# A change to a kernel

A Trainium2 kernel in raw Bass. Each change is traced through the code before it is run; then its result is given, and at the end why.

## The inputs

From the reference program:

~~~python
kernel_name = 'mk_seq_postln_d1_jaxref_r2_ef2616'
_drawn_inputs = setup_inputs
def setup_inputs(seed: int=0):
    np.random.seed(seed)
    _w = jnp.asarray
    def _L0_attn_setup():
        import jax, jax.numpy as jnp
        import numpy as np
        B, N, D = (4, 2048, 512)
        H, M = (16, 128)
        DH = D // H
        def _feature_map(t, omega):
            t_omega = jnp.einsum('bhnd,dm->bhnm', t, omega)
            norm_sq = 0.5 * jnp.sum(t * t, axis=-1, keepdims=True)
            return jnp.exp(t_omega - norm_sq)
        key = jax.random.key(seed)
        ks = jax.random.split(key, 6)
        x = jax.random.normal(ks[0], (B, N, D), dtype=jnp.float32)
        Wqkv = jax.random.normal(ks[1], (D, 3 * D), dtype=jnp.float32) * 0.02
        bqkv = jnp.zeros((3 * D,), dtype=jnp.float32)
        Wout = jax.random.normal(ks[2], (D, D), dtype=jnp.float32) * 0.02
        bout = jnp.zeros((D,), dtype=jnp.float32)
        omega = jax.random.normal(ks[3], (DH, M), dtype=jnp.float32)
        return {'x': x, 'Wqkv': Wqkv, 'bqkv': bqkv, 'Wout': Wout, 'bout': bout, 'omega': omega}
    _L0_attn_in = _L0_attn_setup()
    def _L0_ffn_setup():
        import jax, jax.numpy as jnp
        import numpy as np
        R = 64
        key = jax.random.key(seed)
        k1, k2, k3 = jax.random.split(key, 3)
        B, S, D_IN, D_OUT = (8, 2048, 512, 512)
        x = jax.random.normal(k1, (B, S, D_IN), dtype=jnp.float32)
        weight = jax.random.normal(k2, (D_OUT, D_IN), dtype=jnp.float32) * (1.0 / np.sqrt(D_IN))
        disha = jax.random.normal(k3, (R, D_OUT), dtype=jnp.float32) * 0.01
        return {'x': x, 'weight': weight, 'disha': disha}
    _L0_ffn_in = _L0_ffn_setup()
    _d = {'L0_attn_x': _L0_attn_in['x'], 'L0_attn_Wqkv': _L0_attn_in['Wqkv'], 'L0_attn_bqkv': _L0_attn_in['bqkv'], 'L0_attn_Wout': _L0_attn_in['Wout'], 'L0_attn_bout': _L0_attn_in['bout'], 'L0_attn_omega': _L0_attn_in['omega'], 'L0_ffn_weight': _L0_ffn_in['weight'], 'L0_ffn_disha': _L0_ffn_in['disha']}
    _x0 = _d['L0_attn_x']
    _d['L0_attn_x'] = jax.random.normal(jax.random.fold_in(jax.random.key(seed), 1), (8, 2048, 512), dtype=_x0.dtype)
    del _x0
    return _d
def setup_inputs(seed=0):
    import zlib
    import numpy as np
    out = dict(_drawn_inputs(seed))
    spreads = {'L0_attn_bqkv': (0.0, 0.1), 'L0_attn_bout': (0.0, 0.1)}
    factors = {}
    for name, (base, spread) in spreads.items():
        noise = np.random.default_rng([zlib.crc32(name.encode()), seed]).standard_normal(out[name].shape)
        drawn = base * np.exp(spread * noise) if base else spread * noise
        out[name] = jnp.asarray(drawn.astype(out[name].dtype))
    for name, factor in factors.items():
        out[name] = (out[name] * factor).astype(out[name].dtype)
    return out
~~~

## The kernel

This version passes the check below. Parts that the changes do not touch are left out, as marked.

~~~python
from contextlib import ExitStack
import concourse.bass as bass
from concourse import mybir
F32 = mybir.dt.float32
F16 = mybir.dt.float16
BF16 = mybir.dt.bfloat16
ALU = mybir.AluOpType
ACT = mybir.ActivationFunctionType
B, N, D = 8, 2048, 512
H, M = 16, 128
DH = D // H
P = 128
CHUNK = 512
CPB = N // CHUNK
TPC = CHUNK // P
KB = D // P
G = D // P
HPG = H // G
HALF = CHUNK // 2
W1 = DH + 1
WS = 16.0
NORM_MIN = -60000.0
STACK = 98
NORM_STEP = P // H
MOVES = 16 * (3 * HPG + 2)
LN_EPS = 1e-5
DEN_EPS = 1e-6
ORDER = """
KP0. KF7' KP0 QN' KF8' KV6' Z0' FF1'. KV7' FF1' AT2' KF9' KV8' KP1. NM6' KP1 KF10' NM7' WO2'. KV9'
WO2' AT3' QF0 KF11' KP2. Y2' KV10' Z1' KP2 QP0. KF12' KV11' QF1 QP0 WO3'. KV12' QF2 KF13' WO3' YT2'
KP3. KF14' QF3 KP3 KV13' QF4 KF15' QP1. KV14' Y3' QF5 KN QF6 QP1 FF2'. QF7 KV15' FF2' KFIN' VP0.
YT3' Z2' VP0 NM0 FF3'. FF3' NM1 VP1. AT0 NM2 VP1 QF8 Z3' KF0 NM3 QP2. QP2 KF1 WO0. KV0 QF9 WO0 KF2
VP2. AT1 KV1 QF10 Y0 VP2 KF3 QF11 WO1. QF12 YT0 KV2 QF13 WO1 QF14 QP3. KF4 QF15 XS QP3 KV3 Y1 VP3.
VP3 KV4 FF0. KF5 NM4 FF0 YT1 KV5 KF6 NM5
"""
ORDER_FIRST = """
KP0. KF4' KP0 KV3' KF5' KP1. KFIN' KV4' KF6' KP1 KV5' KF7' KP2. KV6' KF8' KP2 KV7' KF9' KP3. KV8' KF10'
# ... lines 38 to 40 left out
ORDER_K = """
KP0. KF4' KP0 KV3' KF5' KP1. KV4' KF6' KP1 KV5' KF7' KP2. KV6' KF8' KV7' KF9' KP2 KV8' KF10' KP3. KV9' KF11'
KV10' KF12' KP3 KV11' KF13' KV12' KF14' VP0. KV13' KF15' KV14' KN VP0 KV15' VP1. VP1 VP2. VP2 XS KF0
VP3. KF1 KV0 VP3 KF2 KV1 KF3 KV2
"""
ORDER_LAST = """
QN' FF1'. AT2' KF7' NM6' FF1' KV6' KF8' KV7' KF9' Z0' WO2'. KV8' NM7' KF10' KV9' WO2' AT3' KF11' Z1'
QP0. KV10' KF12' QP0 KV11' KV12' Y2' QF0 KF13' KF14' WO3'. YT2' KV13' WO3' QP1. KF15' KV14' QF1 QP1
QF2 Y3' FF2'. YT3' KV15' QF3 KFIN' FF2' QF4 QP2. QF5 QP2 QF6 QF7 Z2' QP3. NM0 QP3 NM1 FF3'. AT0 FF3'
NM2 QF8 NM3 WO0. Z3' QF9 WO0 AT1 QF10 QF11 WO1. Y0 QF12 WO1 QF13 YT0 QF14 QF15 FF0. Y1 FF0 NM4 YT1
NM5
"""
def pieces(text):
    out = []
    for word in text.split():
        kind = word.rstrip(".'0123456789")
        index = int(word[len(kind):].rstrip(".'") or 0)
        halved = kind in ("KP", "VP", "QP", "WO", "FF")
        out.append((kind, index, "first" if word.endswith(".") else "last" if halved else "all",
                    int("'" in word)))
    return out
def later(order, kinds):
    keyed = [(n + kinds.get(p[0], 0) + (0.5 if p[0] in kinds else 0), p) for n, p in enumerate(order)]
    return [p for _, p in sorted(keyed, key=lambda x: x[0])]
PE_ORDERS = [pieces(text) for text in (ORDER_FIRST, ORDER, ORDER_LAST, ORDER_K)]
ENDED = [[p for p in order if p[2] != "first"] for order in PE_ORDERS]
DVE_LAGS = {"AT": 1, "FF": 1, "KF": 1, "KP": 1, "QF": 1, "QN": 2, "QP": 1, "VP": 1, "WO": 2, "YT": 2, "Z": 1}
DVE_ORDERS = [later(order, DVE_LAGS) for order in ENDED]
SP_ORDERS = 4 * [pieces("""
XT NRQ' ST0' ST1' STK LX1 LX0 NRK ST2' ST3' LX3 LX2 STQ
""")]
A_KINDS = ("KP", "VP", "KN", "KF", "KV", "KFIN", "XS", "XT", "STK", "NRK")
Q_KINDS = ("QP", "QN", "STQ", "NRQ")
def build(nc, xt, x, wqkv, bqk, bv, wout, bout, omega, wffn, disha, out):
    ctx = ExitStack()
    with ctx:
        def sb(name, shape, dt):
            return ctx.enter_context(nc.sbuf_tensor(name, shape, dt))
        def ps(name):
            return ctx.enter_context(nc.psum_tensor(name, [P, 512], F32))
        def sem(name):
            return ctx.enter_context(nc.semaphore(name))
        wqkv_hi, wqkv_lo = (sb(f"wqkv_{s}", [P, KB, 3 * D], F16) for s in ("hi", "lo"))
        wout_hi, wout_lo = (sb(f"wout_{s}", [P, KB, D], F16) for s in ("hi", "lo"))
        wffn_hi, wffn_lo = (sb(f"wffn_{s}", [P, KB, D], F16) for s in ("hi", "lo"))
        xt_f = sb("xt_f", [P, KB, CHUNK], F32)
        xt_hi, xt_lo = (sb(f"xt_{s}", [P, CPB, KB, CHUNK], F16) for s in ("hi", "lo"))
# ... lines 88 to 91 left out
        squares = {s: sb(f"squares_{s}", [P, G, CHUNK], F32) for s in "kq"}
# ... lines 93 to 101 left out
        attn = sb("attn", [P, D], F32)
        at_hi, at_lo = (sb(f"at_{s}", [P, KB, P], F16) for s in ("hi", "lo"))
        yt_hi, yt_lo = (sb(f"yt_{s}", [P, 2, KB, P], F16) for s in ("hi", "lo"))
        rows = sb("rows", [P, TPC, D], F32)
        stats = sb("stats", [P, 2, 6], F32)
        mean_var = sb("mean_var", [P, 2, 2, 2], F32)
        rstd = sb("rstd", [P, 2, 2], F32)
        minus_half = sb("minus_half", [P, 1], F32)
        bias_qk = sb("bias_qk", [P, 2 * G], F32)
        bias_qk16 = sb("bias_qk16", [P, 2 * G], F32)
# ... lines 112 to 114 left out
        omega_s = sb("omega_s", [P, M], F16)
        norm_w = sb("norm_w", [P, 32], F32)
        ident = sb("ident", [P, P], F32)
        w_stage = q_feat[:, :, :].rearrange("p h n -> p (h n)").rearrange("p (s n) -> p s n", s=2)
        w_place = [w_stage[:, 0, 0:3 * D], w_stage[:, 1, 0:3 * D]] + \
            [squares[s][:, :, :].rearrange("p g n -> p (g n)")[:, 0:3 * D] for s in "kq"] + \
            [w_stage[:, 0, :], w_stage[:, 1, :]]
        kv_f = squares["k"][:, :, :].rearrange("p g n -> p (g n)")[:, 0:H * W1].rearrange(
# ... lines 123 to 125 left out
        kv_ps = [ps("kv_ps0"), ps("kv_ps1")]
        bank_a, bank_kf = ps("bank_a"), ps("bank_kf")
        bank_qf, bank_nm = ps("bank_qf"), ps("bank_nm")
        bank_x, bank_y = ps("bank_x"), ps("bank_y")
        def bank_of(b, c, kind, i):
            if kind in ("KP", "VP", "KN"):
                if isinstance(b, int) and b == 0:
                    return bank_x if kind == "KN" and shared(b, c) else bank_a if kind == "KN" else bank_y if i % 2 else bank_a
                return bank_a
            return bank_y if kind in ("WO", "FF") else bank_x
        def heads(bank):
            return bank[:, 0:8 * W1].rearrange("p (h w) -> p h w", w=W1)
        SETUP_JOBS = KB + 2
        names = """const_loaded w_hi w_ready pool_const dve_const setup kp_done vp_done kn_done kf_done kv_done
            k_hi k_sq k_lo v_hi_done v_lo_done kn_hi kn_lo k_exp kfl kfin fin_a fin_b fin_c k_stacked
            qp_done qn_done qf_done nm_done at_done wo_done yt_done ff_done q_hi q_sq q_lo qn_hi qn_lo
            q_exp qfl q_stacked den_done rec_done normed at_hi_done at_lo_done yt_hi_done yt_lo_done
            xb_done r1_done st1 ag1 var1 rstd1 y_done r2_done st2 ag2 var2 rstd2 z_done
            xt_loaded xt_hi_done xt_lo_done dve_waited sp_waited""".split()
        S = {n: sem(n) for n in names}
        w_loaded = [sem(f"w_loaded{n}") for n in range(SETUP_JOBS)]
        x_loaded = [sem(f"x_loaded{t}") for t in range(TPC)]
        stored = [sem(f"stored{t}") for t in range(TPC)]
        def wait(eng, name, value):
            if not isinstance(value, int) or value > 0:
                eng.wait_ge(S[name] if isinstance(name, str) else name, value)
        def chunk_of(b, c, kind, back=0):
            first = 0 if kind in A_KINDS else CPB - 1 if kind in Q_KINDS else CPB
            return CPB * b + c - back - first
        def runs(b, c, kind, back=0):
            return not isinstance(b, int) or 0 <= chunk_of(b, c, kind, back) < B * CPB
        def order_at(b, c):
            if not isinstance(b, int):
                return 1
            return 3 if b < 0 or b == 0 and c < CPB - 1 else 0 if b == 0 else 2 if b >= B else 1
        def shared(b, c):
            return order_at(b, c) == 3
        def slots(eng, orders, step):
            def slot(b, c):
                for kind, i, what, back in orders[order_at(b, c)]:
                    if runs(b, c, kind, back) and (kind != "KFIN" or (c - back) % CPB == CPB - 1):
                        step(b, c - back, kind, i, what)
            def iteration(b):
                for c in range(CPB):
                    slot(b, c)
            for b in range(B + 1):
                iteration(b)
            slot(B, CPB)
        block = ctx.enter_context(nc.Block())
        @block.sync
        def _(sp):
            def load_xt(k):
                sp.dma_start(xt_f[:, :, :], xt[k, :, :, :]).then_inc(S["xt_loaded"], 16)
# ... lines 179 to 193 left out
            def carry():
                sp.sem_inc(S["sp_waited"], 1)
            def load_x(b, c, t, n):
                tile = TPC * n + t
                wait(sp, stored[t], 16 * n)
                carry()
                sp.dma_start(rows[:, t, :], x[tile if isinstance(b, int) else sp.snap(tile), :, :]
                             ).then_inc(x_loaded[t], 16)
            def store(b, c, t, n):
                tile = TPC * n + t
                wait(sp, "z_done", tile + 1)
                carry()
                sp.dma_start(out[tile if isinstance(b, int) else sp.snap(tile), :, :], rows[:, t, :]
                             ).then_inc(stored[t], 16)
            def stack_up(s, n, name):
                def rows_of(row, t):
                    for j in range(HPG):
                        sp.dma_start(stack[s][DH * row:DH * (row + 1), :, j, :],
                                     t[DH * j:DH * (j + 1), :, :]).then_inc(S[name], 16)
# ... lines 213 to 219 left out
            def stack_norms(s, n, name):
                wait(sp, f"{s}n_lo", n + 1)
                for r in range(2):
                    sp.dma_start(stack[s][96 + r:97 + r, :, :, :].rearrange("p g j n -> p (g j) n"),
                                 half_norm[0:P:NORM_STEP, r, :]).then_inc(S[name], 16)
            def step(b, c, kind, i, what):
                kA, j, jq = 4 * b + c, 4 * b - 4 + c, 4 * b - 3 + c
                if kind == "XT":
                    n = (kA + 1) % (B * CPB)
                    n = n if isinstance(b, int) else sp.snap(n)
                    wait(sp, "xt_lo_done", kA + 1)
                    carry()
                    load_xt(n)
                elif kind == "STK":
                    stack_up("k", kA, "k_stacked")
                elif kind == "NRK":
                    stack_norms("k", kA, "k_stacked")
                elif kind == "STQ":
                    stack_up("q", jq, "q_stacked")
                elif kind == "NRQ":
                    stack_norms("q", jq, "q_stacked")
                elif kind == "LX":
                    load_x(b, c, i, j)
                elif kind == "ST":
                    store(b, c, i, j)
            slots(sp, SP_ORDERS, step)
            for t in range(TPC):
                sp.wait_ge(stored[t], 16 * B * CPB)
            sp.wait_ge(S["xt_loaded"], 16 * (B * CPB + 1))
        @block.tensor
        def _(pe):
            pe.wait_ge(S["setup"], 1)
            pe.wait_ge(S["pool_const"], 2)
            FREED = {"KP": ("k_lo", 4), "VP": ("v_lo_done", 4), "KN": ("kn_lo", 1), "QP": ("q_lo", 4),
                     "QN": ("qn_lo", 1), "AT": ("at_lo_done", 4), "YT": ("yt_lo_done", 4),
                     "WO": ("r1_done", 4), "FF": ("r2_done", 4)}
            def bank_free(b, c, kind, i):
                bank = bank_of(b, c, kind, i)
                order = ENDED[order_at(b, c)]
                at = next(n for n, p in enumerate(order) if p[:2] == (kind, i))
                there, order = c + order[at][3], order[:at]
                while not isinstance(b, int) and there > -CPB or isinstance(b, int) and CPB * b + there >= 0:
                    for k, n, _, back in reversed(order):
                        where = b + there // CPB if isinstance(b, int) else b
                        if k in FREED and bank_of(where, there % CPB, k, n) is bank and runs(b, there, k, back):
                            name, per = FREED[k]
                            wait(pe, name, per * chunk_of(b, there, k, back) + n + 1)
                            return
                    there -= 1
                    order = ENDED[order_at(b + there // CPB if isinstance(b, int) else b, there % CPB)]
            def twelve(bank, parts, what, done):
                at = [(kb, s, m) for kb in range(KB) for s, m in (("hi", "hi"), ("lo", "hi"), ("hi", "lo"))]
                for n in (range(0, 6) if what == "first" else range(6, 12)):
                    lhs, rhs = parts(*at[n])
                    last = nc.tensor.matmul(bank[:, :], lhs, rhs, start=n == 0, stop=n == 11)
                if what == "last":
                    last.then_inc(S[done], 1)
            w3, xt_p = {"hi": wqkv_hi, "lo": wqkv_lo}, {"hi": xt_hi, "lo": xt_lo}
            at_p, wo_p = {"hi": at_hi, "lo": at_lo}, {"hi": wout_hi, "lo": wout_lo}
            yt_p, wf_p = [{"hi": yt_hi[:, u, :, :], "lo": yt_lo[:, u, :, :]} for u in range(2)], {"hi": wffn_hi, "lo": wffn_lo}
            def norms(bank, done):
                for g in range(G):
                    last = nc.tensor.matmul(bank[32 * g:32 * (g + 1), :],
                                            norm_w[:, :], squares[done[0]][:, g, :], start=True, stop=True,
                                            skip_group_check=True)
                last.then_inc(S[done], 1)
            def step(b, c, kind, i, what):
# ... lines 287 to 303 left out
                elif kind == "KF":
                    t, g = i // G, i % G
                    if i == 0:
                        wait(pe, "k_stacked", MOVES * (kA + 1))
                    wait(pe, "k_exp", 16 * kA + i)
                    for jj in range(HPG):
                        last = nc.tensor.matmul(bank_kf[:, M * jj:M * (jj + 1)],
                                                stack["k"][0:STACK, g, jj, P * t:P * (t + 1)],
                                                omega_s[0:STACK, :], start=True, stop=True)
                    last.then_inc(S["kf_done"], 1)
                elif kind == "KV":
                    t, g = i // G, i % G
                    if g == 0:
                        wait(pe, "v_lo_done", TPC * kA + t + 1)
                    if i == 0 and c == 0:
                        wait(pe, "kfin", b)
                    wait(pe, "kfl", 16 * kA + i + 1)
                    for jj in range(HPG):
                        h = HPG * g + jj
# ... lines 323 to 342 left out
                elif kind == "QN":
                    wait(pe, "q_sq", G * (jq + 1))
                    bank_free(b, c, kind, i)
                    norms(bank_of(b, c, kind, i), "qn_done")
                elif kind == "QF":
                    half, pair = i // 8, i % 8
                    if i == 0:
                        wait(pe, "q_stacked", MOVES * (j + 1))
                    wait(pe, "q_exp", 16 * j + i)
                    for e in range(2):
                        hh = 2 * pair + e
                        last = nc.tensor.matmul(bank_qf[:, HALF * e:HALF * (e + 1)], omega_s[0:STACK, :],
                                                stack["q"][0:STACK, hh % G, hh // G,
                                                           HALF * half:HALF * (half + 1)],
                                                start=True, stop=True)
                    last.then_inc(S["qf_done"], 1)
                elif kind == "NM":
                    t, u = i // 2, i % 2
                    wait(pe, "qfl", 16 * j + 8 * (t // 2 + 1))
                    if i == 0:
                        wait(pe, "kfin", b)
                    wait(pe, "normed", 8 * j + i)
                    for hl in range(8):
                        h = 8 * u + hl
                        hh = G * (h % HPG) + h // HPG
                        pos = slice(P * (t % 2), P * (t % 2 + 1))
                        o = bank_nm[:, W1 * hl:W1 * (hl + 1)]
                        nc.tensor.matmul(o, q_feat_hi[:, hh, pos], kv_hi[:, h, :], start=True, stop=False)
                        nc.tensor.matmul(o, q_feat_hi[:, hh, pos], kv_lo[:, h, :], start=False, stop=False)
                        last = nc.tensor.matmul(o, q_feat_lo[:, hh, pos], kv_hi[:, h, :], start=False,
                                                stop=True)
                    last.then_inc(S["nm_done"], 1)
                elif kind in ("AT", "YT"):
                    if kind == "AT":
                        wait(pe, "normed", 8 * j + 2 * i + 2)
                    else:
                        wait(pe, "y_done", TPC * j + i + 1)
                    bank_free(b, c, kind, i)
                    src = attn[:, :] if kind == "AT" else rows[:, i, :]
                    for kb in range(KB):
                        last = nc.tensor.transpose(bank_x[:, P * kb:P * (kb + 1)],
                                                   src[:, P * kb:P * (kb + 1)], ident[:, :])
                    last.then_inc(S["at_done" if kind == "AT" else "yt_done"], 1)
                elif kind in ("WO", "FF"):
                    if what == "first":
                        wait(pe, "at_lo_done" if kind == "WO" else "yt_lo_done", TPC * j + i + 1)
                        bank_free(b, c, kind, i)
                    l, r = (at_p, wo_p) if kind == "WO" else (yt_p[i % 2], wf_p)
# ... lines 391 to 394 left out
        def _(act):
# ... lines 396 to 403 left out
            def square(s, bank, i, first_bias):
                m = first_bias + i
                nc.scalar.activation(squares[s][:, i, :], bank[:, :], ACT.Square,
                                     bias=bias_qk[:, m:m + 1], scale=1.0 / WS).then_inc(S[f"{s}_sq"], 1)
            def step(b, c, kind, i, what):
                kA, j, jq = 4 * b + c, 4 * b - 4 + c, 4 * b - 3 + c
                if kind == "KP":
                    project("k", bank_of(b, c, kind, i), kA, i, G)
                    if i == 0:
                        wait(act, "kn_done", kA)
                        if c == 1:
                            wait(act, "kfin", b)
                    square("k", bank_of(b, c, kind, i), i, G)
                elif kind == "QP":
                    project("q", bank_x, jq, i, 0)
                    if i == 0:
                        wait(act, "qn_done", jq)
                    square("q", bank_x, i, 0)
                elif kind == "VP":
                    wait(act, "vp_done", TPC * kA + i + 1)
                    if i == 0:
                        wait(act, "kv_done", 16 * kA)
                    nc.scalar.activation(v_hi[:, i, :, 0:DH],
                                         bank_of(b, c, kind, i)[:, :].rearrange("p (h d) -> p h d", d=DH),
                                         ACT.Copy).then_inc(S["v_hi_done"], 1)
                elif kind == "KF":
                    wait(act, "kf_done", 16 * kA + i + 1)
                    wait(act, "kv_done", 16 * kA + i - 1)
                    nc.scalar.activation(k_feat[:, i % 2, :], bank_kf[:, :], ACT.Exp,
                                         scale=1.0 / WS).then_inc(S["k_exp"], 1)
                elif kind == "QF":
                    wait(act, "qf_done", 16 * j + i + 1)
                    if isinstance(b, int) and j == 0 and i == 0:
                        wait(act, "w_ready", SETUP_JOBS)
                    if i % 8 == 0:
                        wait(act, "nm_done", 8 * j + i // 2)
                    pair = i % 8
                    nc.scalar.activation(q_feat[:, 2 * pair:2 * pair + 2, :],
                                         bank_qf[:, :].rearrange("p (e n) -> p e n", e=2), ACT.Exp,
                                         scale=1.0 / WS).then_inc(S["q_exp"], 1)
                elif kind == "AT":
                    wait(act, "at_done", TPC * j + i + 1)
                    wait(act, "wo_done", TPC * j + i)
                    nc.scalar.activation(at_hi[:, :, :], bank_x[:, :].rearrange("p (k n) -> p k n", k=KB),
                                         ACT.Copy).then_inc(S["at_hi_done"], 1)
                elif kind == "YT":
                    wait(act, "yt_done", TPC * j + i + 1)
                    wait(act, "ff_done", TPC * j + i - 1)
                    nc.scalar.activation(yt_hi[:, i % 2, :, :], bank_x[:, :].rearrange("p (k n) -> p k n", k=KB),
                                         ACT.Copy).then_inc(S["yt_hi_done"], 1)
            slots(act, ENDED, step)
        @block.vector
        def _(dve):
# ... lines 457 to 464 left out
            def split_x(slot, k):
                wait(dve, "xt_loaded", 16 * (k + 1))
                v.tensor_copy(xt_hi[:, slot, :, :], xt_f[:, :, :]).then_inc(S["xt_hi_done"], 1)
            def split_w(n, hi, lo):
                v.tensor_scalar(hi, w_place[n], WS, None, ALU.mult).then_inc(S["w_hi"], 1)
                dve.wait_ge(S["w_hi"], n + 1)
                v.scalar_tensor_tensor(out=lo, in0=w_place[n], scalar=WS, in1=hi, op0=ALU.mult,
                                       op1=ALU.subtract).then_inc(S["w_ready"], 1)
# ... lines 473 to 478 left out
            v.tensor_copy(omega_s[0:96, :], omega_f[0:96, :]).then_inc(S["dve_const"], 1)
            v.tensor_scalar(bias_qk16[:, :], bias_qk[:, :], WS, None, ALU.mult).then_inc(S["dve_const"], 1)
            v.tensor_scalar(bias_v16[:, :], bias_v16[:, :], WS, None, ALU.mult).then_inc(S["dve_const"], 1)
            dve.wait_ge(S["dve_const"], 11)
            v.tensor_tensor(omega_s[64:96, :], omega_f[64:96, :], omega_s[64:96, :],
                            ALU.subtract).then_inc(S["dve_const"], 1)
            dve.wait_ge(S["dve_const"], 12)
            dve.wait_ge(S["w_ready"], KB)
            v.memset(den[:, :, :], 1.0).then_inc(S["setup"], 1)
            for n, hi, lo in ((KB, wout_hi, wout_lo), (KB + 1, wffn_hi, wffn_lo)):
                dve.wait_ge(w_loaded[n], 16)
                if n == KB + 1:
                    for kb in range(KB):
                        at = w_place[n][:, D * kb:D * (kb + 1)]
                        v.tensor_tensor(at, at, attn[:, :], ALU.add).then_inc(S["dve_const"], 1)
                    dve.wait_ge(S["dve_const"], 12 + KB)
                split_w(n, *(w[:, :, :].rearrange("p k n -> p (k n)") for w in (hi, lo)))
            def stats_of(src, ln, u, before, value, s_name, a_name, v_name, n):
                dve.wait_ge(before, value)
                v.bn_stats(stats[:, ln, :], src).then_inc(S[s_name], 1)
                dve.wait_ge(S[s_name], n)
                dve.sem_inc(S["dve_waited"], 1)
                v.bn_aggr(mean_var[:, ln, u, :], stats[:, ln, :]).then_inc(S[a_name], 1)
                dve.wait_ge(S[a_name], n)
                v.tensor_scalar(mean_var[:, ln, u, 1:2], mean_var[:, ln, u, 1:2], LN_EPS, None,
                                ALU.add).then_inc(S[v_name], 1)
            def t_low(s, bank, n, i, first_bias):
                wait(dve, f"{s}_sq", G * n + i + 1)
                if i == 0:
                    wait(dve, f"{s}_stacked", MOVES * n)
                m = first_bias + i
                v.scalar_tensor_tensor(out=t_lo[s][:, i, :], in0=bank[:, :], scalar=bias_qk16[:, m:m + 1],
                                       in1=t_hi[s][:, i, :], op0=ALU.add,
                                       op1=ALU.subtract).then_inc(S[f"{s}_lo"], 1)
            def norm_parts(s, bank, n, k_moved, q_moved):
                wait(dve, f"{s}n_done", n + 1)
                wait(dve, "k_stacked", MOVES * k_moved)
# ... lines 516 to 522 left out
            def step(b, c, kind, i, what):
# ... lines 524 to 553 left out
                elif kind == "KFIN":
# ... lines 555 to 567 left out
                    for uu in range(2):
                        dst = kv_f[:, 8 * uu:8 * uu + 8, 0:DH]
                        v.tensor_tensor(dst, heads(kv_ps[uu])[:, :, 0:DH], dst, ALU.add).then_inc(S["fin_b"], 1)
                    wait(dve, "fin_b", 2 * done + 2)
                    v.tensor_copy(kv_hi[:, :, :], kv_f[:, :, :]).then_inc(S["fin_c"], 1)
                    wait(dve, "fin_c", done + 1)
                    v.tensor_tensor(kv_lo[:, :, :], kv_f[:, :, :], kv_hi[:, :, :],
                                    ALU.subtract).then_inc(S["kfin"], 1)
                elif kind == "NM":
                    t, uu = i // 2, i % 2
                    m = 8 * j + i + 1
                    wait(dve, "nm_done", m)
                    src = heads(bank_nm)
                    v.tensor_scalar(den[:, 0, :], src[:, :, DH:W1].rearrange("p h o -> p (h o)"), DEN_EPS,
                                    None, ALU.add).then_inc(S["den_done"], 1)
                    wait(dve, "den_done", m)
                    v.reciprocal(den[:, 1, :], den[:, 0, :]).then_inc(S["rec_done"], 1)
                    wait(dve, "rec_done", m)
                    if uu == 0:
                        wait(dve, "at_done", TPC * j + t)
                    v.tensor_tensor(attn[:, 256 * uu:256 * (uu + 1)].rearrange("p (h d) -> p h d", d=DH),
                                    src[:, :, 0:DH],
# ... lines 590 to 595 left out
                elif kind == "YT":
                    wait(dve, "yt_hi_done", n)
                    v.tensor_tensor(yt_lo[:, u, :, :], bank_x[:, :].rearrange("p (k n) -> p k n", k=KB),
                                    yt_hi[:, u, :, :], ALU.subtract).then_inc(S["yt_lo_done"], 1)
                elif kind == "WO":
                    wait(dve, "wo_done", n)
                    wait(dve, "xb_done", n)
                    v.scalar_tensor_tensor(out=rows[:, i, :], in0=bank_y[:, :], scalar=1.0 / WS / WS,
                                           in1=rows[:, i, :], op0=ALU.mult,
                                           op1=ALU.add).then_inc(S["r1_done"], 1)
                    stats_of(rows[:, i, :], 0, u, S["r1_done"], n, "st1", "ag1", "var1", n)
                elif kind == "Y":
                    wait(dve, "rstd1", n)
                    v.tensor_scalar(rows[:, i, :], rows[:, i, :], mean_var[:, 0, u, 0:1], rstd[:, 0, u:u + 1],
                                    ALU.subtract, ALU.mult).then_inc(S["y_done"], 1)
                elif kind == "FF":
                    wait(dve, "ff_done", n)
                    v.scalar_tensor_tensor(out=rows[:, i, :], in0=bank_y[:, :], scalar=1.0 / WS,
                                           in1=rows[:, i, :], op0=ALU.mult,
                                           op1=ALU.add).then_inc(S["r2_done"], 1)
                    stats_of(rows[:, i, :], 1, u, S["r2_done"], n, "st2", "ag2", "var2", n)
                elif kind == "Z":
                    wait(dve, "rstd2", n)
                    v.tensor_scalar(rows[:, i, :], rows[:, i, :], mean_var[:, 1, u, 0:1], rstd[:, 1, u:u + 1],
                                    ALU.subtract, ALU.mult).then_inc(S["z_done"], 1)
                elif kind == "XS":
                    wait(dve, "qp_done", G * (kA - 2))
                    split_x((c + 1) % CPB, kA + 1)
            slots(dve, DVE_ORDERS, step)
        @block.gpsimd
        def _(pool):
            nc.gpsimd.memset(ident[:, :], 0.0).then_inc(S["pool_const"], 1)
            pool.wait_ge(S["pool_const"], 1)
            nc.gpsimd.affine_select(out=ident[:, :], in_=ident[:, :], compare_op=ALU.not_equal, fill=1.0,
                                    base=0, pattern=[[-1, P]], channel_multiplier=1
# ... lines 631 to 633 left out
            def split_x_low(slot, k):
                wait(pool, "xt_hi_done", k + 1)
                for kb in range(KB):
                    last = nc.gpsimd.tensor_tensor(xt_lo[:, slot, kb, :], xt_f[:, kb, :],
                                                   xt_hi[:, slot, kb, :], ALU.subtract)
                last.then_inc(S["xt_lo_done"], 1)
            def add_bias(j, t):
                wait(pool, x_loaded[t], 16 * (j + 1))
                nc.gpsimd.tensor_tensor(rows[:, t, :], rows[:, t, :], bias_out[:, :],
                                        ALU.add).then_inc(S["xb_done"], 1)
            split_x_low(0, 0)
            BIAS_BEHIND = (("NM", 0), ("NM", 2), ("QF", 12), ("NM", 4))
            def step(b, c, kind, i, what):
                kA, j = 4 * b + c, 4 * b - 4 + c
                if kind in ("WO", "FF"):
                    ln = 0 if kind == "WO" else 1
                    wait(pool, f"var{ln + 1}", TPC * j + i + 1)
                    nc.gpsimd.tensor_tensor(rstd[:, ln, i % 2:i % 2 + 1], mean_var[:, ln, i % 2, 1:2],
                                            minus_half[:, :], ALU.pow).then_inc(S[f"rstd{ln + 1}"], 1)
                elif (kind, i) in BIAS_BEHIND:
                    add_bias(j, BIAS_BEHIND.index((kind, i)))
                elif kind == "XS":
                    split_x_low((c + 1) % CPB, kA + 1)
            slots(pool, ENDED, step)
_OUT_SHAPE = (B, N, D)
def kernel(**inputs):
# ... lines 660 to 674 left out
        "wffn": _np.ascontiguousarray(_np.asarray(inputs["L0_ffn_weight"]).T),
        "disha": _np.ascontiguousarray(inputs["L0_ffn_disha"]),
    }
    nc = _bacc.Bacc("TRN2", target_bir_lowering=False, num_devices=1)
    args = [nc.dram_tensor(n, a.shape, mybir.dt.from_np(a.dtype), kind="ExternalInput").ap()
            for n, a in arrays.items()]
    out = nc.dram_tensor("out", (n_tiles, P, D), F32, kind="ExternalOutput").ap()
# ... lines 682 to 685 left out
~~~

## The check

Each version is built for the chip and then run in the instruction-level simulator with its race detector on. The run must end, and the outputs must be finite and agree with the reference within bounds. A version can fail by a data race, a semaphore race, a deadlock, NaN or inf, wrong values, a read of memory that it has not written, or a refusal by the build. The simulator fills memory that was never written with NaN and refuses most reads of bytes that still belong to an earlier tile.

## Change 1, to the kernel above

~~~diff
--- before.py
+++ after.py
@@ -26,12 +26,12 @@
 LN_EPS = 1e-5
 DEN_EPS = 1e-6
 ORDER = """
-KP0. KF7' KP0 QN' KF8' KV6' Z0' FF1'. KV7' FF1' AT2' KF9' KV8' KP1. NM6' KP1 KF10' NM7' WO2'. KV9'
-WO2' AT3' QF0 KF11' KP2. Y2' KV10' Z1' KP2 QP0. KF12' KV11' QF1 QP0 WO3'. KV12' QF2 KF13' WO3' YT2'
-KP3. KF14' QF3 KP3 KV13' QF4 KF15' QP1. KV14' Y3' QF5 KN QF6 QP1 FF2'. QF7 KV15' FF2' KFIN' VP0.
-YT3' Z2' VP0 NM0 FF3'. FF3' NM1 VP1. AT0 NM2 VP1 QF8 Z3' KF0 NM3 QP2. QP2 KF1 WO0. KV0 QF9 WO0 KF2
-VP2. AT1 KV1 QF10 Y0 VP2 KF3 QF11 WO1. QF12 YT0 KV2 QF13 WO1 QF14 QP3. KF4 QF15 XS QP3 KV3 Y1 VP3.
-VP3 KV4 FF0. KF5 NM4 FF0 YT1 KV5 KF6 NM5
+KP0. KF7' Z0' KP0 QN' KF8' KV6' FF1'. KV7' FF1' AT2' KF9' KV8' KP1. NM6' KP1 Z1' KF10' NM7' WO2'. KV9'
+WO2' AT3' QF0 KF11' KP2. KV10' KP2 QP0. KF12' KV11' QF1 QP0 WO3'. KV12' QF2 KF13' WO3' YT2' KP3. KF14'
+QF3 KP3 KV13' QF4 KF15' QP1. KV14' QF5 KN QF6 QP1 FF2'. QF7 KV15' FF2' KFIN' VP0. YT3' VP0 QP2. NM0 Z2'
+QP2 FF3'. NM1 FF3' VP1. AT0 NM2 VP1 Z3' QF8 KF0 NM3 KF1 WO0. KV0 QF9 WO0 KF2 VP2. AT1 KV1 QF10 VP2 KF3
+QF11 WO1. QF12 YT0 KV2 QF13 WO1 QF14 QP3. KF4 QF15 XS QP3 KV3 VP3. YT1 VP3 KV4 FF0. KF5 NM4 FF0 KV5 KF6
+NM5
 """
 ORDER_FIRST = """
 KP0. KF4' KP0 KV3' KF5' KP1. KFIN' KV4' KF6' KP1 KV5' KF7' KP2. KV6' KF8' KP2 KV7' KF9' KP3. KV8' KF10'
@@ -42,13 +42,18 @@
 KP0. KF4' KP0 KV3' KF5' KP1. KV4' KF6' KP1 KV5' KF7' KP2. KV6' KF8' KV7' KF9' KP2 KV8' KF10' KP3. KV9' KF11'
 KV10' KF12' KP3 KV11' KF13' KV12' KF14' VP0. KV13' KF15' KV14' KN VP0 KV15' VP1. VP1 VP2. VP2 XS KF0
 VP3. KF1 KV0 VP3 KF2 KV1 KF3 KV2
+WM
 """
 ORDER_LAST = """
-QN' FF1'. AT2' KF7' NM6' FF1' KV6' KF8' KV7' KF9' Z0' WO2'. KV8' NM7' KF10' KV9' WO2' AT3' KF11' Z1'
-QP0. KV10' KF12' QP0 KV11' KV12' Y2' QF0 KF13' KF14' WO3'. YT2' KV13' WO3' QP1. KF15' KV14' QF1 QP1
-QF2 Y3' FF2'. YT3' KV15' QF3 KFIN' FF2' QF4 QP2. QF5 QP2 QF6 QF7 Z2' QP3. NM0 QP3 NM1 FF3'. AT0 FF3'
-NM2 QF8 NM3 WO0. Z3' QF9 WO0 AT1 QF10 QF11 WO1. Y0 QF12 WO1 QF13 YT0 QF14 QF15 FF0. Y1 FF0 NM4 YT1
-NM5
+Z0' QN' FF1'. AT2' KF7' NM6' FF1' KV6' KF8' KV7' KF9' WO2'. KV8' NM7' Z1' KF10' KV9' WO2' AT3' KF11'
+QP0. KV10' KF12' QP0 KV11' KV12' QF0 KF13' KF14' WO3'. YT2' KV13' WO3' QP1. KF15' KV14' QF1 QP1 QF2 FF2'.
+YT3' KV15' QF3 FF2' KFIN' QF4 QP2. QF5 QP2 QF6 QF7 Z2' QP3. NM0 QP3 NM1 FF3'. AT0 FF3' NM2 QF8 NM3 Z3'
+QF9 WO0. QF10 WO0 AT1 QF11 QF12 WO1. YT0 QF13 WO1 QF14 QF15 FF0. YT1 FF0 NM4 NM5
+"""
+ORDER_Q = """
+QN' FF1'. AT2' Z0' NM6' FF1' NM7' WO2'. QF0 WO2' AT3' QF1 QP0. Z1' QF2 QP0 QF3 WO3'. YT2' QF4 WO3' QF5 QP1.
+QF6 QP1 QF7 FF2'. YT3' FF2' NM0 NM1 QP2. NM2 AT0 QP2 NM3 Z2' FF3'. QF8 FF3' QF9 WO0. QF10 WO0 AT1 QF11 QP3.
+Z3' QF12 QP3 QF13 WO1. YT0 QF14 WO1 QF15 FF0. NM4 YT1 FF0 NM5
 """
 def pieces(text):
     out = []
@@ -62,14 +67,14 @@
 def later(order, kinds):
     keyed = [(n + kinds.get(p[0], 0) + (0.5 if p[0] in kinds else 0), p) for n, p in enumerate(order)]
     return [p for _, p in sorted(keyed, key=lambda x: x[0])]
-PE_ORDERS = [pieces(text) for text in (ORDER_FIRST, ORDER, ORDER_LAST, ORDER_K)]
+PE_ORDERS = [pieces(text) for text in (ORDER_FIRST, ORDER, ORDER_LAST, ORDER_K, ORDER_Q)]
 ENDED = [[p for p in order if p[2] != "first"] for order in PE_ORDERS]
-DVE_LAGS = {"AT": 1, "FF": 1, "KF": 1, "KP": 1, "QF": 1, "QN": 2, "QP": 1, "VP": 1, "WO": 2, "YT": 2, "Z": 1}
+DVE_LAGS = {"AT": 1, "FF": 1, "KF": 1, "KFIN": 1, "KP": 1, "QF": 1, "QN": 2, "QP": 1, "VP": 1, "WO": 1, "YT": 1}
 DVE_ORDERS = [later(order, DVE_LAGS) for order in ENDED]
-SP_ORDERS = 4 * [pieces("""
+SP_ORDERS = 5 * [pieces("""
 XT NRQ' ST0' ST1' STK LX1 LX0 NRK ST2' ST3' LX3 LX2 STQ
 """)]
-A_KINDS = ("KP", "VP", "KN", "KF", "KV", "KFIN", "XS", "XT", "STK", "NRK")
+A_KINDS = ("KP", "VP", "KN", "KF", "KV", "KFIN", "XS", "XT", "STK", "NRK", "WM")
 Q_KINDS = ("QP", "QN", "STQ", "NRQ")
 def build(nc, xt, x, wqkv, bqk, bv, wout, bout, omega, wffn, disha, out):
     ctx = ExitStack()
@@ -105,7 +110,9 @@
         rows = sb("rows", [P, TPC, D], F32)
         stats = sb("stats", [P, 2, 6], F32)
         mean_var = sb("mean_var", [P, 2, 2, 2], F32)
-        rstd = sb("rstd", [P, 2, 2], F32)
+        floor = sb("floor", [P, 2], F32)
+        rstd = sb("rstd", [P, 2], F32)
+        shift = sb("shift", [P, 2], F32)
         minus_half = sb("minus_half", [P, 1], F32)
         bias_qk = sb("bias_qk", [P, 2 * G], F32)
         bias_qk16 = sb("bias_qk16", [P, 2 * G], F32)
@@ -116,6 +123,7 @@
         norm_w = sb("norm_w", [P, 32], F32)
         ident = sb("ident", [P, P], F32)
         w_stage = q_feat[:, :, :].rearrange("p h n -> p (h n)").rearrange("p (s n) -> p s n", s=2)
+        ones = squares["q"][:, 0, 0:P]
         w_place = [w_stage[:, 0, 0:3 * D], w_stage[:, 1, 0:3 * D]] + \
             [squares[s][:, :, :].rearrange("p g n -> p (g n)")[:, 0:3 * D] for s in "kq"] + \
             [w_stage[:, 0, :], w_stage[:, 1, :]]
@@ -140,7 +148,7 @@
             k_hi k_sq k_lo v_hi_done v_lo_done kn_hi kn_lo k_exp kfl kfin fin_a fin_b fin_c k_stacked
             qp_done qn_done qf_done nm_done at_done wo_done yt_done ff_done q_hi q_sq q_lo qn_hi qn_lo
             q_exp qfl q_stacked den_done rec_done normed at_hi_done at_lo_done yt_hi_done yt_lo_done
-            xb_done r1_done st1 ag1 var1 rstd1 y_done r2_done st2 ag2 var2 rstd2 z_done
+            xb_done r1_done st1 ag1 floor_done st2 ag2 var2 rstd2 z_done w_summed w_mean w_even pool_pow
             xt_loaded xt_hi_done xt_lo_done dve_waited sp_waited""".split()
         S = {n: sem(n) for n in names}
         w_loaded = [sem(f"w_loaded{n}") for n in range(SETUP_JOBS)]
@@ -157,7 +165,11 @@
         def order_at(b, c):
             if not isinstance(b, int):
                 return 1
-            return 3 if b < 0 or b == 0 and c < CPB - 1 else 0 if b == 0 else 2 if b >= B else 1
+            if b == B:
+                return 4 if alone(b, c) else 2
+            return 3 if b < 0 or b == 0 and c < CPB - 1 else 0 if b == 0 else 1
+        def alone(b, c):
+            return b == B and c > 0
         def shared(b, c):
             return order_at(b, c) == 3
         def slots(eng, orders, step):
@@ -252,7 +264,7 @@
             pe.wait_ge(S["pool_const"], 2)
             FREED = {"KP": ("k_lo", 4), "VP": ("v_lo_done", 4), "KN": ("kn_lo", 1), "QP": ("q_lo", 4),
                      "QN": ("qn_lo", 1), "AT": ("at_lo_done", 4), "YT": ("yt_lo_done", 4),
-                     "WO": ("r1_done", 4), "FF": ("r2_done", 4)}
+                     "WO": ("r1_done", 4), "FF": ("z_done", 4)}
             def bank_free(b, c, kind, i):
                 bank = bank_of(b, c, kind, i)
                 order = ENDED[order_at(b, c)]
@@ -311,6 +323,13 @@
                                                 stack["k"][0:STACK, g, jj, P * t:P * (t + 1)],
                                                 omega_s[0:STACK, :], start=True, stop=True)
                     last.then_inc(S["kf_done"], 1)
+                elif kind == "WM":
+                    if kA == 0:
+                        wait(pe, "w_summed", KB)
+                        for kb in range(KB):
+                            last = nc.tensor.matmul(bank_nm[:, :], ones, w_place[KB + 1][:, D * kb:D * (kb + 1)],
+                                                    start=kb == 0, stop=kb == KB - 1)
+                        last.then_inc(S["w_mean"], 1)
                 elif kind == "KV":
                     t, g = i // G, i % G
                     if g == 0:
@@ -348,10 +367,12 @@
                     half, pair = i // 8, i % 8
                     if i == 0:
                         wait(pe, "q_stacked", MOVES * (j + 1))
-                    wait(pe, "q_exp", 16 * j + i)
+                    paired = alone(b, c)
+                    wait(pe, "q_exp", 16 * j + (max(i - 1, 0) if paired else i))
+                    bank = bank_kf if paired and i % 2 else bank_qf
                     for e in range(2):
                         hh = 2 * pair + e
-                        last = nc.tensor.matmul(bank_qf[:, HALF * e:HALF * (e + 1)], omega_s[0:STACK, :],
+                        last = nc.tensor.matmul(bank[:, HALF * e:HALF * (e + 1)], omega_s[0:STACK, :],
                                                 stack["q"][0:STACK, hh % G, hh // G,
                                                            HALF * half:HALF * (half + 1)],
                                                 start=True, stop=True)
@@ -361,12 +382,14 @@
                     wait(pe, "qfl", 16 * j + 8 * (t // 2 + 1))
                     if i == 0:
                         wait(pe, "kfin", b)
-                    wait(pe, "normed", 8 * j + i)
+                    paired = alone(b, c)
+                    wait(pe, "normed", 8 * j + (max(i - 1, 0) if paired else i))
+                    bank = kv_ps[0] if paired and i % 2 else bank_nm
                     for hl in range(8):
                         h = 8 * u + hl
                         hh = G * (h % HPG) + h // HPG
                         pos = slice(P * (t % 2), P * (t % 2 + 1))
-                        o = bank_nm[:, W1 * hl:W1 * (hl + 1)]
+                        o = bank[:, W1 * hl:W1 * (hl + 1)]
                         nc.tensor.matmul(o, q_feat_hi[:, hh, pos], kv_hi[:, h, :], start=True, stop=False)
                         nc.tensor.matmul(o, q_feat_hi[:, hh, pos], kv_lo[:, h, :], start=False, stop=False)
                         last = nc.tensor.matmul(o, q_feat_lo[:, hh, pos], kv_hi[:, h, :], start=False,
@@ -376,7 +399,7 @@
                     if kind == "AT":
                         wait(pe, "normed", 8 * j + 2 * i + 2)
                     else:
-                        wait(pe, "y_done", TPC * j + i + 1)
+                        wait(pe, "r1_done", TPC * j + i + 1)
                     bank_free(b, c, kind, i)
                     src = attn[:, :] if kind == "AT" else rows[:, i, :]
                     for kb in range(KB):
@@ -439,8 +462,13 @@
                         wait(act, "nm_done", 8 * j + i // 2)
                     pair = i % 8
                     nc.scalar.activation(q_feat[:, 2 * pair:2 * pair + 2, :],
-                                         bank_qf[:, :].rearrange("p (e n) -> p e n", e=2), ACT.Exp,
+                                         (bank_kf if alone(b, c) and i % 2 else bank_qf)[:, :].rearrange(
+                                             "p (e n) -> p e n", e=2), ACT.Exp,
                                          scale=1.0 / WS).then_inc(S["q_exp"], 1)
+                elif kind == "Z":
+                    wait(act, "rstd2", TPC * j + i + 1)
+                    nc.scalar.activation(rows[:, i, :], bank_y[:, :], ACT.Identity, bias=shift[:, i % 2:i % 2 + 1],
+                                         scale=rstd[:, i % 2:i % 2 + 1]).then_inc(S["z_done"], 1)
                 elif kind == "AT":
                     wait(act, "at_done", TPC * j + i + 1)
                     wait(act, "wo_done", TPC * j + i)
@@ -487,21 +515,30 @@
             v.memset(den[:, :, :], 1.0).then_inc(S["setup"], 1)
             for n, hi, lo in ((KB, wout_hi, wout_lo), (KB + 1, wffn_hi, wffn_lo)):
                 dve.wait_ge(w_loaded[n], 16)
-                if n == KB + 1:
-                    for kb in range(KB):
-                        at = w_place[n][:, D * kb:D * (kb + 1)]
-                        v.tensor_tensor(at, at, attn[:, :], ALU.add).then_inc(S["dve_const"], 1)
-                    dve.wait_ge(S["dve_const"], 12 + KB)
-                split_w(n, *(w[:, :, :].rearrange("p k n -> p (k n)") for w in (hi, lo)))
-            def stats_of(src, ln, u, before, value, s_name, a_name, v_name, n):
-                dve.wait_ge(before, value)
+                if n == KB:
+                    split_w(n, *(w[:, :, :].rearrange("p k n -> p (k n)") for w in (hi, lo)))
+            v.memset(ones, 1.0 / D).then_inc(S["dve_const"], 1)
+            for kb in range(KB):
+                at = w_place[KB + 1][:, D * kb:D * (kb + 1)]
+                v.tensor_tensor(at, at, attn[:, :], ALU.add).then_inc(S["dve_const"], 1)
+            dve.wait_ge(S["dve_const"], 13 + KB)
+            dve.wait_ge(S["pool_const"], 2)
+            for kb in range(KB):
+                at = w_place[KB + 1][:, D * kb + P * kb:D * kb + P * (kb + 1)]
+                v.tensor_tensor(at, at, ident[:, :], ALU.add).then_inc(S["w_summed"], 1)
+            def even_w():
+                dve.wait_ge(S["w_mean"], 1)
+                for kb in range(KB):
+                    at = w_place[KB + 1][:, D * kb:D * (kb + 1)]
+                    v.tensor_tensor(at, at, bank_nm[:, :], ALU.subtract).then_inc(S["w_even"], 1)
+                dve.wait_ge(S["w_even"], KB)
+                split_w(KB + 1, *(w[:, :, :].rearrange("p k n -> p (k n)") for w in (wffn_hi, wffn_lo)))
+            def stats_of(src, ln, u, s_name, a_name, n):
                 v.bn_stats(stats[:, ln, :], src).then_inc(S[s_name], 1)
                 dve.wait_ge(S[s_name], n)
                 dve.sem_inc(S["dve_waited"], 1)
                 v.bn_aggr(mean_var[:, ln, u, :], stats[:, ln, :]).then_inc(S[a_name], 1)
                 dve.wait_ge(S[a_name], n)
-                v.tensor_scalar(mean_var[:, ln, u, 1:2], mean_var[:, ln, u, 1:2], LN_EPS, None,
-                                ALU.add).then_inc(S[v_name], 1)
             def t_low(s, bank, n, i, first_bias):
                 wait(dve, f"{s}_sq", G * n + i + 1)
                 if i == 0:
@@ -577,7 +614,7 @@
                     t, uu = i // 2, i % 2
                     m = 8 * j + i + 1
                     wait(dve, "nm_done", m)
-                    src = heads(bank_nm)
+                    src = heads(kv_ps[0] if alone(b, c) and i % 2 else bank_nm)
                     v.tensor_scalar(den[:, 0, :], src[:, :, DH:W1].rearrange("p h o -> p (h o)"), DEN_EPS,
                                     None, ALU.add).then_inc(S["den_done"], 1)
                     wait(dve, "den_done", m)
@@ -603,21 +640,21 @@
                     v.scalar_tensor_tensor(out=rows[:, i, :], in0=bank_y[:, :], scalar=1.0 / WS / WS,
                                            in1=rows[:, i, :], op0=ALU.mult,
                                            op1=ALU.add).then_inc(S["r1_done"], 1)
-                    stats_of(rows[:, i, :], 0, u, S["r1_done"], n, "st1", "ag1", "var1", n)
-                elif kind == "Y":
-                    wait(dve, "rstd1", n)
-                    v.tensor_scalar(rows[:, i, :], rows[:, i, :], mean_var[:, 0, u, 0:1], rstd[:, 0, u:u + 1],
-                                    ALU.subtract, ALU.mult).then_inc(S["y_done"], 1)
+                    wait(dve, "r1_done", n)
+                    wait(dve, "var2", n - 2)
+                    stats_of(rows[:, i, :], 0, u, "st1", "ag1", n)
+                    v.tensor_scalar(floor[:, u:u + 1], mean_var[:, 0, u, 1:2], LN_EPS, WS * WS * LN_EPS,
+                                    ALU.add, ALU.mult).then_inc(S["floor_done"], 1)
                 elif kind == "FF":
                     wait(dve, "ff_done", n)
-                    v.scalar_tensor_tensor(out=rows[:, i, :], in0=bank_y[:, :], scalar=1.0 / WS,
-                                           in1=rows[:, i, :], op0=ALU.mult,
-                                           op1=ALU.add).then_inc(S["r2_done"], 1)
-                    stats_of(rows[:, i, :], 1, u, S["r2_done"], n, "st2", "ag2", "var2", n)
-                elif kind == "Z":
-                    wait(dve, "rstd2", n)
-                    v.tensor_scalar(rows[:, i, :], rows[:, i, :], mean_var[:, 1, u, 0:1], rstd[:, 1, u:u + 1],
-                                    ALU.subtract, ALU.mult).then_inc(S["z_done"], 1)
+                    wait(dve, "rstd2", n - 2)
+                    stats_of(bank_y[:, :], 1, u, "st2", "ag2", n)
+                    wait(dve, "floor_done", n)
+                    v.tensor_tensor(mean_var[:, 1, u, 1:2], mean_var[:, 1, u, 1:2], floor[:, u:u + 1],
+                                    ALU.add).then_inc(S["var2"], 1)
+                elif kind == "WM":
+                    if kA == 0:
+                        even_w()
                 elif kind == "XS":
                     wait(dve, "qp_done", G * (kA - 2))
                     split_x((c + 1) % CPB, kA + 1)
@@ -645,11 +682,15 @@
             BIAS_BEHIND = (("NM", 0), ("NM", 2), ("QF", 12), ("NM", 4))
             def step(b, c, kind, i, what):
                 kA, j = 4 * b + c, 4 * b - 4 + c
-                if kind in ("WO", "FF"):
-                    ln = 0 if kind == "WO" else 1
-                    wait(pool, f"var{ln + 1}", TPC * j + i + 1)
-                    nc.gpsimd.tensor_tensor(rstd[:, ln, i % 2:i % 2 + 1], mean_var[:, ln, i % 2, 1:2],
-                                            minus_half[:, :], ALU.pow).then_inc(S[f"rstd{ln + 1}"], 1)
+                if kind == "FF":
+                    u = i % 2
+                    wait(pool, "var2", TPC * j + i + 1)
+                    wait(pool, "z_done", TPC * j + i - 1)
+                    nc.gpsimd.tensor_tensor(rstd[:, u:u + 1], mean_var[:, 1, u, 1:2], minus_half[:, :],
+                                            ALU.pow).then_inc(S["pool_pow"], 1)
+                    wait(pool, "pool_pow", TPC * j + i + 1)
+                    nc.gpsimd.tensor_scalar(shift[:, u:u + 1], mean_var[:, 1, u, 0:1], rstd[:, u:u + 1], -1.0,
+                                            ALU.mult, ALU.mult).then_inc(S["rstd2"], 1)
                 elif (kind, i) in BIAS_BEHIND:
                     add_bias(j, BIAS_BEHIND.index((kind, i)))
                 elif kind == "XS":
@@ -675,7 +716,7 @@
         "wffn": _np.ascontiguousarray(_np.asarray(inputs["L0_ffn_weight"]).T),
         "disha": _np.ascontiguousarray(inputs["L0_ffn_disha"]),
     }
-    nc = _bacc.Bacc("TRN2", target_bir_lowering=False, num_devices=1)
+    nc = _bacc.Bacc("TRN2", target_bir_lowering=False, num_devices=1, dynamic_dma_scratch_size=4096)
     args = [nc.dram_tensor(n, a.shape, mybir.dt.from_np(a.dtype), kind="ExternalInput").ap()
             for n, a in arrays.items()]
     out = nc.dram_tensor("out", (n_tiles, P, D), F32, kind="ExternalOutput").ap()
~~~

### Trace

1. Diff, hunk by hunk.
 - ORDER, ORDER_LAST: rewritten. ORDER_K: gains `WM`. ORDER_Q: new. DVE_LAGS: `KFIN` 1, `WO` and `YT` 1, `Z` gone.
 - Buffers: `floor`, `rstd`, `shift` of [P, 2]; `ones` aliases `squares["q"]`.
 - Semaphores: `floor_done`, `w_summed`, `w_mean`, `w_even`, `pool_pow` in; `var1`, `rstd1`, `y_done`, `r2_done` out.
 - `order_at`: slot (8,0) uses ORDER_LAST; (8,1) to (8,4) use ORDER_Q. `alone` is new.
 - FREED: `FF` is released by `z_done`.
 - PE: `WM` into `bank_nm`; paired QF on `bank_kf`; paired NM on `kv_ps[0]`; YT waits `r1_done`.
 - ACT: Z reads `bank_y`. DVE: identity folded into the FFN weight, which is then centred; stats come from `bank_y`. Pool: pow, then shift. DMA scratch 4096.

2. Algebra. The weight becomes W' = W + `disha` (repeated over the input rows) + I, minus its mean over input rows: `ones` holds 1/D, contracted over 4 blocks of 128. Then r1·W' equals the centred row times the weight. `bank_y` carries 16 times that, and `floor` is 256·eps·(v1+eps), so rstd of var+floor gives both layer norms. Is the eps scaled right? 256 matches WS squared, so values agree.

3. Weight setup. `dve_const` reaches 12, `memset(ones)` makes 13, four adds make 17 = `13 + KB`. Job 3 read the `ones` bytes, and `dve.wait_ge(S["w_ready"], KB)` precedes the memset. `ident` is guarded by `pool_const` 2. `w_summed` 4, `w_mean` 1, `w_even` 4 chain through PE and back, and `w_hi` reaches 6 in `split_w`. Could ACT overwrite the staging in `q_feat` first? `wait(act, "w_ready", SETUP_JOBS)` at j = 0 stops it.

4. Does WM block? PE reaches it after KV2, which needs `kfl` 3. In DVE order KF3 (position +1.5) comes before WM, and it needs only ACT's third and fourth exps, with `kv_done` 2 from KV1. Slot (0,0) proceeds. The first NM in `bank_nm` waits `qfl`, raised by work that follows `even_w`.

5. Do the piece sets match across slots? ORDER, ORDER_LAST and ORDER_Q leave NM0–5, AT0–1, WO0–1, YT0–1, FF0 unprimed, and the next text primes NM6–7, AT2–3, WO2–3, YT2–3, FF1–3, Z0–3. K pieces end in slot (8,0), so ORDER_Q needs none.

6. Small statistics. WO waits `var2` n-2 before replacing `floor[u]`; FF waits `rstd2` n-2 before replacing `mean_var[:,1,u]`; Pool waits `z_done` n-2 before `rstd[u]` and `shift[u]`, and `pool_pow` n before reading `rstd`. Does WO1 wait for a later FF on DVE? FF3' precedes it in all three texts, so the count arrives. Dropping `r2_done` is covered: rows are overwritten by ACT only after `rstd2`, which follows `ff_done` and therefore the transpose.

7. `bank_y` now stays busy until ACT's Z. For WO2' in ORDER, ACT meets Z1' after KP1, DVE meets FF1' shortly after its matmul, and Pool FF1' needs only Z3 of the previous chunk. FF3' waits for Z2', placed before ACT's QP2. Pool's NM0 bias waits LX0, behind ST1' and Z1', already served. QF12's bias waits ST3' and so Z3', whose Pool FF3' stands earlier. No cycle appears.

8. Paired banks. QF i waits `q_exp` 16j+i-1, so exp i-2 has left the same bank. `bank_kf` had its last K exp in slot (8,0), before QF15's exp there. NM1 into `kv_ps[0]` follows NM0's `wait(pe, "kfin", b)` with b = 8. ACT and DVE choose by the same `alone(b, c) and i % 2`, and a primed piece passes its origin c to every engine.

9. Split accumulations in ORDER_Q: is anything on the same bank placed between the halves? `QP0. Z1' QF2 QP0`, `QP1. QF6 QP1`, `QP3. Z3' QF12 QP3`: no `bank_x` user inside. But `QP2. NM2 AT0 QP2` encloses AT0. `bank_of` ends with `return bank_y if kind in ("WO", "FF") else bank_x`; QP and AT both get `bank_x`, and AT writes `nc.tensor.transpose(bank_x[:, P * kb:P * (kb + 1)], ...)`. ACT also takes QP from `bank_x` explicitly.

10. Does it run? Slot (8,1): QP chunk is 32+1-3 = 30, AT chunk is 29, both in range. Slot (8,2) has 31 and 30. So QP2's matmuls 0–5 accumulate in `bank_x`, then four transposes overwrite all 512 columns, then matmuls 6–11 arrive with `start=False`.

11. Does a wait close it? `bank_free` for AT0 scans ENDED, which drops first halves: its predecessor there is YT3', so it waits only `yt_lo_done`. QP2 follows AT0 in ENDED. The second half goes through `twelve`, which holds no wait. PE's QP branch lies in left-out lines; the printed WO/FF branch waits only under `what == "first"`, and a `bank_free` in the second half would also not save the overwritten sum.

12. Consequence. After AT0 raises `at_done`, ACT copies `bank_x` to `at_hi` and DVE reads it for `at_lo`. PE moves directly to matmuls 6–11 into that same bank; no printed line makes it wait for `at_lo_done`. The Trainium skill's PSUM page says a TensorE write and another engine's read on the same bank and quadrant collide, and must be guarded by semaphore. Independently, QP2 of chunk 30 loses half its products and gains attention values.

13. Other texts: ORDER has `QP2. NM0 Z2' QP2`, ORDER_LAST `QP2. QF5 QP2`; neither encloses an AT or YT. `WO`/`FF` halves enclose AT or YT, but on `bank_y` against `bank_x`, so they are safe.

14. Weighing: the unordered PE write against ACT's and DVE's reads of `bank_x` in slot (8,1) should be met before outputs are compared; wrong values lie behind it. A group check that objects to a transpose inside an open accumulation is possible but not shown. The forecast is a data race.

Verdict before the run: it fails with a data race (chance of passing: 4 in 100).

### Result

The version deadlocked.

~~~text
DeadlockException: Deadlock detected!
simulate(): machine quiescent with 20 timeline(s) still parked — deadlock:
  Core 0: ACT waits for PE, PE waits for ACT.
  Core 0: ACT is stuck at I-34906 (EventSemaphore, just before kernel.py:475): at_done (Sem129) is 114 and must be >= 115. PE I-28816 (Matmult, kernel.py:406) would add 1, but comes 10 instructions after I-28805, where PE is stuck; 13 more instructions would a
~~~

## Trying a fix

ACT lacks `at_done` 115 = 4·28+2+1: AT2' in slot (8,1), under ORDER_Q. PE stands at I-28805, the first FF1' matmul, before I-28816; five more FF1' matmuls, AT2's `normed` wait and four transposes make the ten. There `bank_free` wants `z_done` 4·28+0+1 = 113, but ACT meets Z0' behind AT2'. The rest of the message is cut. Change 1's `z_done` release with this text sets it off. Every Z must precede, on ACT, any piece that waits for what PE issues behind the half it frees: Z1' stands behind QF0, Z3' behind QF10. `QP2. NM2 AT0 QP2` (step 9) likely waits for AT0 in its first half. DVE's lag puts NM4 (45) before QF15 (45.5), likely the last `qfl` that PE's NM4 needs. Reordering ORDER_Q cures all, keeping the release.

~~~diff
--- before.py
+++ after.py
@@ -52,7 +52,7 @@
 """
 ORDER_Q = """
-QN' FF1'. AT2' Z0' NM6' FF1' NM7' WO2'. QF0 WO2' AT3' QF1 QP0. Z1' QF2 QP0 QF3 WO3'. YT2' QF4 WO3' QF5 QP1.
-QF6 QP1 QF7 FF2'. YT3' FF2' NM0 NM1 QP2. NM2 AT0 QP2 NM3 Z2' FF3'. QF8 FF3' QF9 WO0. QF10 WO0 AT1 QF11 QP3.
-Z3' QF12 QP3 QF13 WO1. YT0 QF14 WO1 QF15 FF0. NM4 YT1 FF0 NM5
+Z0' QN' FF1'. AT2' NM6' FF1' NM7' Z1' WO2'. QF0 WO2' AT3' QF1 QP0. QF2 QP0 QF3 WO3'. YT2' QF4 WO3' QF5 QP1.
+QF6 QP1 QF7 FF2'. YT3' FF2' NM0 NM1 NM2 AT0 QP2. QP2 NM3 Z2' FF3'. QF8 FF3' QF9 Z3' WO0. QF10 WO0 AT1 QF11 QP3.
+QF12 QP3 QF13 WO1. YT0 QF14 WO1 QF15 FF0. YT1 NM4 FF0 NM5
 """
 def pieces(text):
~~~

Each Z now stands before the half of FF1', WO2', FF3' or WO0 that waits for it, and ACT's earlier pieces need only PE work already issued. AT0 precedes both halves of QP2, so DVE's NM2 still gets its `at_done`. QF15 reaches DVE before NM4. The counts stay the same. The risk is a wait in left-out lines of DVE or PE, or wrong values that the deadlock hid; a pass is likelier. Chance of passing: 77 in 100.

The patched version deadlocked.

~~~text
DeadlockException: Deadlock detected!
simulate(): machine quiescent with 15 timeline(s) still parked — deadlock:
  Core 0: PE waits for DVE, DVE waits for PE.
  Core 0: PE is stuck at I-28813 (Matmult, kernel.py:406): qn_lo (Sem137) is 29 and must be >= 30. DVE I-43369 (TensorScalarPtr, kernel.py:557) would add 1, but comes 6 instructions after I-43358, where DVE is stuck; 2 more instructions would add to it.
  Core 0: DVE is stuck at I-43358 (TensorScalarPtr, kernel.py:618): nm_done (Sem128) is 230 and must be >= 231. PE I-28842 (Matmult, kernel.py:395) would add 1, but comes 28 instructions after I-28813, where PE is stuck; 25 more instructions would add to it.
  Core 0: SP is stuck at I-2019 (DMACopy, kernel.py:235): qn_lo (Sem137) is 29 and must be >= 30. DVE I-43369 (TensorScalarPtr, kernel.py:557) would add 1, but comes 6 instructions after I-43358, where DVE is stuck; 2 more ins
~~~

### A second try, on top of the first

The first deadlock is gone: PE passed FF1'. The first patch fell short by putting Z0' before QN'. In the first line PE, at AT2' of slot (8,1), needs `qn_lo` 30: `bank_free` wants QN' of chunk 29 out of `bank_x`. In the second line DVE holds NM6', needing `nm_done` 231 = 8·28+6+1, whose matmul PE issues behind AT2'. SP's line repeats `qn_lo` and is cut. The ended pieces ran Z0' 0, QN' 1, AT2' 2, NM6' 3; `DVE_LAGS` keys QN' at 1+2+0.5 = 3.5, behind NM6'. With QN' first its key is 2.5. Z0' need only precede FF1'. and AT2', so swapping the two words suffices; the shared lag, which ORDER and ORDER_LAST suit, stays.

~~~diff
--- before.py
+++ after.py
@@ -52,5 +52,5 @@
 """
 ORDER_Q = """
-Z0' QN' FF1'. AT2' NM6' FF1' NM7' Z1' WO2'. QF0 WO2' AT3' QF1 QP0. QF2 QP0 QF3 WO3'. YT2' QF4 WO3' QF5 QP1.
+QN' Z0' FF1'. AT2' NM6' FF1' NM7' Z1' WO2'. QF0 WO2' AT3' QF1 QP0. QF2 QP0 QF3 WO3'. YT2' QF4 WO3' QF5 QP1.
 QF6 QP1 QF7 FF2'. YT3' FF2' NM0 NM1 NM2 AT0 QP2. QP2 NM3 Z2' FF3'. QF8 FF3' QF9 Z3' WO0. QF10 WO0 AT1 QF11 QP3.
 QF12 QP3 QF13 WO1. YT0 QF14 WO1 QF15 FF0. YT1 NM4 FF0 NM5
~~~

DVE now serves QN' at 2.5, NM6' at 3 and AT2' at 3.5. QN' needs only PE work issued before AT2', and NM6' needs AT2' transposed, which ACT and PE reach without DVE's AT2'. Z0' still precedes AT2' on ACT. No later position moves: other bank releases that come from DVE pieces stand behind no NM that PE has yet to issue. The risk is a wait in left-out lines, or wrong values not yet seen. Chance of passing: 83 in 100.

The patched version passed the check.

The run confirms the reordered ORDER_Q in the simulator; it was not run on a chip. The patch cures the fault and keeps the `z_done` release. It gives up the pieces between QP2's halves. Moving Z1', Z3', QP2 and NM4 was not tested alone, and the reasons for QP2 and NM4 guess at left-out lines. "PE passed FF1'" is too wide: PE had passed the first half.

## Why change 1 failed

The rule that decides comes from the code: two in-order queues deadlock when each waits on a later piece of the other. The original kernel released FF by DVE's `r2_done`, so ACT was not in the chain. The Trainium skill gives ScalarE a strict FIFO and keeps matmuls in program order, so a chip would hang too.

The first patch made a second cycle by the same rule. DVE's place is the position in the text plus a lag, so a word put in front of a lagged piece can push it behind another.

The trace in hindsight. Step 7 went wrong. It noted that `bank_y` "now stays busy until ACT's Z", tested this on WO2' in ORDER and on FF3', and closed with "No cycle appears". Reading ORDER_Q's `FF1'. AT2' Z0'` against `"FF": ("z_done", 4)` would have shown the cycle. So would `WO2'. QF0 WO2' AT3' QF1 QP0. Z1'` and `WO0. QF10 WO0 AT1 QF11 QP3. Z3'`.

Step 9's overlap, `QP2. NM2 AT0 QP2` on `bank_x`, stands in the printed order, and step 10's chunk numbers 30 and 29 recount correctly. It lies later in slot (8,1), behind the deadlock, so it was not reached, and step 14 was wrong to rank it first. Step 11 noted that QP2 follows AT0 in ENDED. If QP's left-out branch calls `bank_free` in its first half, as WO and FF do, PE waits there for AT0's `at_lo_done` before it issues AT0. That would be another deadlock, not the forecast race. The patched version has neither: it reads `AT0 QP2. QP2`.

To carry over. When a bank's release moves to another engine's step, check every order text, the newly added one included: the releasing piece must stand on its engine ahead of any piece that needs the waiting engine's later work. Where an engine's order is shifted by lags, work out the shifted order again after every move.
